# A change to a kernel

A Trainium2 kernel in raw Bass. Each change is traced through the code before it is run; then its result is given, and at the end why.

## The inputs

From the reference program:

~~~python
kernel_name = 'mk_pixart_seq_d2_seqx_r8_73e909'
~~~

The reference program's inputs, by name, type and shape:

~~~text
x: float32 [2, 512, 128]
ctx_1024: float32 [2, 77, 128]
cond_1024: float32 [2, 128]
L0_xcond_ln1_g: float32 [128]
L0_xcond_ln1_b: float32 [128]
L0_xcond_aff1_w: float32 [128, 256]
L0_xcond_aff1_b: float32 [256]
L0_xcond_ln2_g: float32 [128]
L0_xcond_ln2_b: float32 [128]
L0_xcond_aff2_w: float32 [128, 256]
L0_xcond_aff2_b: float32 [256]
L0_xcond_sa_qw: float32 [128, 128]
L0_xcond_sa_qb: float32 [128]
L0_xcond_sa_kw: float32 [128, 128]
L0_xcond_sa_kb: float32 [128]
L0_xcond_sa_vw: float32 [128, 128]
L0_xcond_sa_vb: float32 [128]
L0_xcond_sa_ow: float32 [128, 128]
L0_xcond_sa_ob: float32 [128]
L0_xcond_ca_qw: float32 [128, 128]
L0_xcond_ca_qb: float32 [128]
L0_xcond_ca_kw: float32 [128, 128]
L0_xcond_ca_kb: float32 [128]
L0_xcond_ca_vw: float32 [128, 128]
L0_xcond_ca_vb: float32 [128]
L0_xcond_ca_ow: float32 [128, 128]
L0_xcond_ca_ob: float32 [128]
L0_xcond_ffn_w1: float32 [128, 512]
L0_xcond_ffn_b1: float32 [512]
L0_xcond_ffn_w2: float32 [512, 128]
L0_xcond_ffn_b2: float32 [128]
L1_xcond_ln_gamma: float32 [128]
L1_xcond_ln_beta: float32 [128]
L1_xcond_Wq: float32 [128, 128]
L1_xcond_Wk: float32 [128, 128]
L1_xcond_Wv: float32 [128, 128]
L1_xcond_router_W: float32 [384, 3]
L1_xcond_router_b: float32 [3]
L1_xcond_e_w1: float32 [3, 384, 256]
L1_xcond_e_b1: float32 [3, 256]
L1_xcond_e_w2: float32 [3, 256, 128]
L1_xcond_e_b2: float32 [3, 128]
L1_xcond_gate_w1: float32 [384, 128]
L1_xcond_gate_b1: float32 [128]
L1_xcond_gate_w2: float32 [128, 128]
L1_xcond_gate_b2: float32 [128]
L1_xcond_out_w: float32 [128, 128]
L1_xcond_out_b: float32 [128]
~~~

## The kernel

This version passes the check below. Parts that the changes do not touch are left out, as marked.

~~~python
from contextlib import ExitStack
import concourse.bass as bass
from concourse import mybir
F32 = mybir.dt.float32
BF16 = mybir.dt.bfloat16
ALU = mybir.AluOpType
ACT = mybir.ActivationFunctionType
AX = mybir.AxisListType
B, L, D = 2, 512, 128
H, DH = 16, 8
LC = 77
DFF = 512
P = 128
QT = L // P
E, RH = 3, 256
RC = RH // P
NE = E * RC + 1
NF = DFF // P
EPS = 1e-5
SCALE = 1.0 / (DH ** 0.5)
SCALE1 = D ** -0.5
HEADS = 4
GROUPS = H // HEADS
PARTS = 3
Q_RUNS = [(0, 0, 3), (3, 1, 2), (5, 2, 1)]
K_RUNS = [(5, None, 1), (3, None, 2), (0, None, 3)]
STACK_DMAS = 16 * 3
STRIP_DMAS = 16 * 2
STACK = 6 * DH
STRIP = 64
VECTORS = [("ln1_g", 1), ("ln1_b", 1), ("aff1_b", 2), ("ln2_g", 1), ("ln2_b", 1), ("aff2_b", 2),
# ... lines 32 to 35 left out
EARLY = [("vec", sum(n for _, n in VECTORS)), ("aff1_w", 2 * D), ("sa_qw", D), ("sa_kw", D),
         ("sa_vw", D)]
LATE = [("ctxT", B * LC), ("ca_kw", D), ("ca_vw", D), ("Wk", D), ("WqT", D), ("Wv", D),
# ... lines 39 to 41 left out
def places(fields):
    at, out = 0, {}
    for name, n in fields:
        out[name] = at
        at += n
    return out, at
VEC_AT, _ = places(VECTORS)
EARLY_AT, EARLY_N = places(EARLY)
LATE_AT, LATE_N = places(LATE)
SELF, CROSS = 0, 1
TWO_ONES = 1 + 0x3F80 / 2 ** 23
EVENTS = (4 * QT, 4)
OPENING = 2
LEAD = 8
BLOCKS = [(kind, k) for k in range(H // 4) for kind in ("q", "k")]
BUILT = H // 4
FIRST = 4
K_SLOTS = (0, 1, 2, 0, 1, 0)
Q_SLOTS = (0, 0, 0, 1, 1, 2)
ROUND = (0, 1, "M", "M", 2, "V", 3, "M", "M")
WITH_V = ROUND.index("V")
RING = GROUPS
HIDDEN_RING = (3, 6)
CHUNKS = (NE - 1,) + tuple(range(NE - 1))
def plan():
    steps = []
    units = [(kind, b, g) for kind in (SELF, CROSS) for b in range(B) for g in range(GROUPS)]
    rounds = [(u, kt) for u in units for kt in range(QT if u[0] == SELF else 1)]
    todo = [(u, e) for u in units for e in range(EVENTS[u[0]])]
    due = {}
    reach = 2 * GROUPS
    def maxima(last_unit):
        if todo and units.index(todo[0][0]) < last_unit:
            u, e = todo.pop(0)
            steps.append(("maxima", u, e))
            if e == EVENTS[u[0]] - 1:
                steps.append(("split",) + u)
    def put(n, place, step):
        due.setdefault((n, place), []).append(step)
    fill = [("turn_in",), ("block", 4), ("block", 5), ("block", 6), ("block", 7), ("early_v", 0)]
    later = [("early_q",), ("early_k",), ("early_v", 1)]
    steps.append(("stack0",))
    maxima(1)
    for n in range(EVENTS[SELF] - 1):
        maxima(1)
        if n % 2 and fill:
            steps.append(fill.pop(0))
    maxima(2)
    maxima(2)
    steps.append(later.pop(0))
    steps.append(("mrows",) + units[0])
    for n in range(LEAD - 2):
        maxima(2)
        if n % 2 == 0 and later:
            steps.append(later.pop(0))
    steps.append(("stack1",))
    put(0, len(ROUND) - 1, ("ctx_k",))
    put(1, len(ROUND) - 1, ("ctx_v",))
    put(1, len(ROUND) - 1, ("stack_x",))
    put(3, 0, ("strips_q1",))
    put(7, 0, ("strips_k1",))
    for n, step in ((3, "small_ln"), (4, "small_hidden"), (7, "small_router")):
        put(n, len(ROUND) - 1, (step,))
    put(11, 0, ("strips_x",))
    for n in range(3):
        put(11 + n, len(ROUND) - 1, ("fold", n))
    for n, (unit, kt) in enumerate(rounds):
        kind, b, g = unit
        at = units.index(unit)
        last = kt == (QT if kind == SELF else 1) - 1
        if unit == (CROSS, 1, 0):
            steps.append(("values",) + rounds[n - 1] + (n - 1,))
            chain = [step for where in sorted(due) for step in due[where] if step[0] != "reach"]
            due.clear()
            gather, natural, normalise, turn, project, residual = chain
            def group_maxima():
                for _ in range(EVENTS[CROSS]):
                    maxima(len(units))
            steps.extend([gather, ("xblock", 0), ("xblock", 1), natural, normalise, ("xblock", 2)])
            group_maxima()
            steps.extend([turn, ("xblock", 3)])
            group_maxima()
            steps.extend([project, residual, ("xblock", 4), ("mrows", CROSS, 1, 0), ("xblock", 5), ("norm", 0, 0)])
            group_maxima()
            steps.extend([("mrows", CROSS, 1, 1), ("xblock", 6), ("xblock", 7), ("norm_back", 0, 0)])
            group_maxima()
            for c in range(NF):
                steps.append(("ffn1", 0, c))
                if c < 2:
                    steps.append(("mrows", CROSS, 1, GROUPS - 2 + c))
            for c in range(NF):
                put(n + c // 2, WITH_V - 1 + 2 * (c % 2), ("ffn2", 0, c))
            put(n + 2, 0, ("norm", 1, 0))
            put(n + 3, len(ROUND) - 1, ("norm_back", 1, 0))
        if kind == SELF and kt == 2 and units[at + 1][0] == SELF:
            put(n, WITH_V + 2, ("mrows",) + units[at + 1])
        if unit == (SELF, 1, GROUPS - 1):
            put(n, WITH_V + 2, ("mrows", CROSS, 0, kt))
        if last and g % 2 == 1:
            r = g // 2
            put(n + 1, WITH_V + 1, ("gather", kind, b, r))
            put(n + 2, 0 if kind == SELF else WITH_V + 1, ("natural", kind, b, r))
            put(n + 2, 1 if kind == SELF else WITH_V + 2, ("normalise", kind, b, r))
            if r == 1:
                put(n + 2, WITH_V + 2, ("turn", kind, b))
                put(n + 3, WITH_V - 1, ("project", kind, b))
                put(n + 3, WITH_V, ("residual", kind, b))
                if kind == SELF:
                    put(n + 3, len(ROUND) - 1, ("queries", b))
                    put(n + 4, 1, ("rests", b))
                    put(n + 5, len(ROUND) - 1, ("reach", (3 + b) * GROUPS))
                    if b == 0:
                        put(n + 7, len(ROUND) - 1, ("strips_q",))
        for place, token in enumerate(ROUND):
            for step in due.pop((n, place), []):
                if step[0] == "reach":
                    reach = step[1]
                else:
                    steps.append(step)
            if token == "M":
                maxima(reach)
            elif token == "V" and n and unit != (CROSS, 1, 0):
                steps.append(("values",) + rounds[n - 1] + (n - 1,))
            elif token == "V":
                pass
            else:
                steps.append(("scores", unit, kt, n, token))
                steps.append(("exps", unit, kt, n, token))
    steps += [("values",) + rounds[-1] + (len(rounds) - 1,), ("gather", CROSS, 1, 1)]
    steps += [("context", 0), ("natural", CROSS, 1, 1), ("hidden_x", 0, 0), ("normalise", CROSS, 1, 1)]
    steps += [("turn", CROSS, 1), ("hidden_x", 0, 1), ("context_probs", 0), ("project", CROSS, 1), ("residual", CROSS, 1)]
    steps += [("context_value", 0), ("norm", 0, 1)]
    steps += [("hidden_ev", 0, 0), ("router", 0), ("hidden_ev", 0, 1)]
    steps += hidden(0, 2, 3)
    steps += [("norm_back", 0, 1), ("router_probs", 0)]
    steps += hidden(0, 3, 4) + [("gate", 0)]
    steps += [("ffn1", 1, c) for c in range(NF)]
    steps += hidden(0, 4, 5) + [("expert", 0, 0)]
    steps += [("ffn2", 1, c) for c in range(NF)]
    steps += hidden(0, 5, 6) + [("tanh", 0), ("norm", 1, 1)] + hidden(0, 6, 7)
    steps += [("expert", 0, 1), ("norm_back", 1, 1), ("expert", 0, 2), ("context", 1), ("out", 0)]
    steps += [("hidden_x", 1, c) for c in range(3)] + [("context_probs", 1)]
    steps += [("hidden_x", 1, 3), ("context_value", 1), ("hidden_x", 1, 4), ("hidden_x", 1, 5)]
    steps += [("hidden_ev", 1, 0), ("router", 1), ("hidden_ev", 1, 1), ("hidden_ev", 1, 2), ("router_probs", 1)]
    steps += [("gate", 1), ("hidden_ev", 1, 3), ("expert", 1, 0), ("hidden_ev", 1, 4), ("tanh", 1), ("hidden_x", 1, 6)]
    steps += [("hidden_ev", 1, 5), ("expert", 1, 1), ("hidden_ev", 1, 6), ("expert", 1, 2), ("out", 1)]
    return steps
def hidden(b, first, end):
    return [(half, b, c) for c in range(first, end) for half in ("hidden_x", "hidden_ev")]
def counts(steps):
    seen, out = {}, []
    for s in steps:
        k = s[0]
        out.append(seen.get(k, 0))
        seen[k] = out[-1] + 1
    return out
def block_program(nc, x_nat, x_T, early, late, router_b, rows, out):
    steps = plan()
    nth = counts(steps)
    TURNS = {"mrows": "mT_out", "natural": "o_out", "turn": "oT_out", "project": "x_out",
             "queries": "rest_qx", "ctx_k": "kxf_out", "ctx_v": "v1_out", "small_ln": "ln_copied",
             "small_hidden": "hidden_copied", "small_router": "router_copied", "fold": "fold_out"}
    bank_reader, before = [], ("v_out", 2)
    for st, n in zip(steps, nth):
        bank_reader.append(before)
        if st == ("queries", 0):
            before = ("qxf_out", 1)
        elif st[0] in TURNS:
            before = (TURNS[st[0]], 1 if st[0] == "queries" else n + 1)
    event_at, ev = {}, 0
    for s in steps:
        if s[0] == "maxima":
            event_at[s[1:]] = ev
            ev += 1
# ... lines 216 to 220 left out
    ROUNDS = sum(s[0] == "scores" for s in steps) // HEADS
# ... lines 222 to 225 left out
    with ExitStack() as ctx:
        def sb(name, shape, dt=F32):
            return ctx.enter_context(nc.sbuf_tensor(name, shape, dt))
        def psum(name, shape, dt=F32):
            return ctx.enter_context(nc.psum_tensor(name, shape, dt))
        def sem(name):
            return ctx.enter_context(nc.semaphore(name))
# ... lines 233 to 251 left out
        QS = sb("QS", [P, B, H // 2, L], BF16)
        KS = sb("KS", [P, B, H // 2, L], BF16)
        QX = sb("QX", [P, B, H // 2, L], BF16)
        KX = sb("KX", [P, H // 2, B * LC], BF16)
# ... lines 256 to 265 left out
        VS = sb("VS", [P, B * QT, H, 32])
        VX = sb("VX", [LC, B, H, 32])
        PT = sb("PT", [P, 2, HEADS, L])
# ... lines 269 to 272 left out
        U = sb("U", [P, 2, L])
        rden = sb("rden", [P, 2, QT, 8])
        O = sb("O", [P, QT, D])
        OT = sb("OT", [P, L])
# ... lines 277 to 297 left out
        S = psum("S", [P, 3, 512])
        ST = psum("ST", [P, 3, 512])
        UP = psum("UP", [P, 512])
        MB = psum("MB", [P, 512])
        MB16 = MB[:, :].bitcast(BF16)
        def bank(b, i):
            n = 4 * b + i
            if n < 4:
                return ST[:, n, :] if n < 3 else S[:, 2, :]
            return [S[:, 0, :], S[:, 1, :], UP[:, :], MB[:, :]][n - 4]
        def block_bank(n):
            if n < FIRST:
                return [ST[:, 2, :], S[:, 2, :], ST[:, 0, :], MB[:, :]][n]
            return [ST[:, 1, :], ST[:, 2, :], ST[:, 0, :]][(n - FIRST) % 3]
        def mlp_bank(b, c):
            return S[:, c % 2, :] if b == 0 else bank(b, c)
        def mlp_out_bank(b):
            return S[:, 0, :] if b == 0 else bank(b, 3)
        def eh(b, c):
            return ehf[b][:, c * L:(c + 1) * L]
        def norm_bank(site, b, i):
            return S[:, i, :] if (site, b) == (1, 0) else bank(b, i)
        def hidden_bank(b, c):
            if b == 0:
                return bank(0, c % HIDDEN_RING[0])
            return [bank(1, 0), bank(1, 1), bank(0, 2), bank(0, 3), bank(0, 0), bank(0, 1)][c % HIDDEN_RING[1]]
        def expert_bank(b, e):
            return [bank(0, 3), bank(0, 1), bank(0, 2)][e] if b == 0 else [bank(1, 3), bank(1, 1), bank(0, 2)][e]
        def gate_bank(b):
            return bank(0, 3) if b == 0 else bank(1, 2)
        scr_q = nc.dram_tensor("scr_q", [B + 1, 6, P, L], BF16, kind="Internal").ap()
        scr_k = nc.dram_tensor("scr_k", [B, 6, P, L], BF16, kind="Internal").ap()
        scr_kx = nc.dram_tensor("scr_kx", [6, P, B * LC], BF16, kind="Internal").ap()
        def ve(name, i=0, n=1):
            at = EARLY_AT["vec"] + VEC_AT[name] + i
            return w_early[:, at:at + n]
        def we(name, i=0, n=D):
            at = EARLY_AT[name] + i * D
            return w_early[:, at:at + n]
        def wl(name, i=0, n=D):
            at = LATE_AT[name] + i * D
            return w_late[:, at:at + n]
        names = """ld_x0 ld_x1 ld_early ld_xT ld_late ld_small ident16_set ident_set consts ones_set vs_set late_set zeros_set
            selq_zero selk_zero selq_set selk_set kones_set
            aff_ready aff_out stats_out rstd_in rstd_out bn_out normed_out normT_ready xnT_out0 xnT_out1
            q_ready k_ready v_ready q1_out k1_out v_out q2_out k2_out rest_q rest_k q3_out k3_out
            block_ready block_act block_dve qf_ready qf_out split1
            stack_q0 stack_k0 strips_0 stack_q1 stack_k1 stack_qx0 stack_kx strips_1 strips_qx0 xblock_ready xblock_act
            ctx_ready ctx_v_ready kxf_out split_x strips_kx vx_out kT1_out v1_out
            ln_ready hidden_ready router_ready ln_copied hidden_copied router_copied
            mod_step mod2_step mod2_out small_out
            s_ready max_out mp1 mp2 mparts mrows_ready mT_out mrows_in0 mrows_in1
            st_ready exp_out u_ready u_out nat_ready rden_out o_out turn_ready oT_out
            proj_ready x_out qx_ready qx1_out qxf_out split_qx rest_qx qx2_out qx3_out
            n_ready n_stats n_aggr n_var n_rstd n_normed nT_ready nT_out0 nT_out1
            f_ready f_out f2_ready x3_out l_s_ready l_max l_sub l_exp l_sum l_rec l_p l_pT l_pT_out
            l_ev l_ev_out r_ready r_lg r_mx r_sub r_exp r_sum r_rec r_p
# ... lines 355 to 358 left out
        block = ctx.enter_context(nc.Block())
        def stack(eng, scr, dense, runs, done, parts):
            for at, first, times in runs:
                name, n = parts[times - 1 if first is None else first]
                eng.wait_ge(s[name], n)
                if first is None:
                    src = dense[:, 0:times, :]
                else:
                    src = dense[:, first:first + 1, :].to_broadcast([P, times, dense.shape[2]])
                eng.dma_start(scr[at:at + times].rearrange("i p t -> p i t"), src).then_inc(done, 16)
        def strips(eng, dst, scr, done, k0=0):
            for q in range(2):
                src = scr[:, 64 * q:64 * q + 64, :].rearrange("i (d k) t -> i d k t", d=DH)
                eng.dma_start(dst[STRIP * q:STRIP * q + STACK, k0:, :].rearrange("p k t -> p (k t)"),
                              src[:, :, k0:, :].rearrange("i d k t -> i d (k t)")).then_inc(done, 16)
        @block.sync
        def _(sp):
            sp.dma_start(xn[:, 0:QT, :], x_nat[:, 0:QT, :]).then_inc(s["ld_x0"], 16)
            sp.dma_start(w_early[:, :], early).then_inc(s["ld_early"], 16)
            sp.dma_start(xn[:, QT:B * QT, :], x_nat[:, QT:B * QT, :]).then_inc(s["ld_x1"], 16)
            sp.dma_start(w_late[:, :], late).then_inc(s["ld_late"], 16)
            sp.dma_start(xT[:, :, :], x_T).then_inc(s["ld_xT"], 16)
            sp.dma_start(rb_row[:, :], router_b).then_inc(s["ld_small"], 16)
            sp.dma_start(wide_rows[:, :, :], rows).then_inc(s["ld_small"], 16)
            for i, step in enumerate(steps):
                if step[0] == "mrows":
                    kind, b, g = step[1:]
                    n = nth[i]
                    sp.wait_ge(s["mT_out"], n + 1)
                    dst = QS if kind == SELF else QX
                    for q in range(2):
                        row = STRIP * q + STACK
                        sp.dma_start(dst[row:row + PARTS, b, 2 * g:2 * g + 2, :],
                                     mT[2 * PARTS * q:2 * PARTS * (q + 1), n % 2, :]
                                     ).then_inc(s[f"mrows_in{n % 2}"], 16)
                elif step[0] == "stack1":
                    stack(sp, scr_q[1], part1[:, 0, :, :], Q_RUNS, s["stack_q1"], [("split1", x) for x in (1, 3, 4)])
                    stack(sp, scr_k[1], part1[:, 1, :, :], K_RUNS, s["stack_k1"], [("split1", x) for x in (5, 7, 8)])
                elif step[0] == "strips_q1":
                    sp.wait_ge(s["stack_q1"], STACK_DMAS)
                    strips(sp, QS[:, 1, :, :], scr_q[1], s["strips_1"])
                elif step[0] == "strips_k1":
                    sp.wait_ge(s["late_set"], 1)
                    sp.wait_ge(s["stack_k1"], STACK_DMAS)
                    strips(sp, KS[:, 1, :, :], scr_k[1], s["strips_1"])
                elif step[0] == "stack_x":
                    stack(sp, scr_kx, partx[:, :, :], K_RUNS, s["stack_kx"], [("split_x", x) for x in (1, 3, 4)])
                elif step[0] == "strips_x":
                    sp.wait_ge(s["ones_set"], 2)
                    sp.wait_ge(s["stack_kx"], STACK_DMAS)
                    strips(sp, KX[:, :, :], scr_kx, s["strips_kx"])
            for b in range(B):
                for half in range(2):
                    sp.wait_ge(s["y_out"], 2 * b + half + 1)
                    sp.dma_start(out[b, half * L // 2:(half + 1) * L // 2, :].rearrange("(t p) d -> p t d", p=P),
                                 y[:, b, half * L // 2:(half + 1) * L // 2].rearrange("p (t d) -> p t d", d=D)
                                 ).then_inc(s["stored"], 16)
            sp.wait_ge(s["stored"], 2 * 16 * B)
        @block.gpsimd
        def _(pool):
            g = nc.gpsimd
            def select_ones(t, n, sem, pattern):
                pool.wait_ge(s["zeros_set"], n)
                g.affine_select(out=t, in_=t, compare_op=ALU.not_equal, fill=1.0, base=0, pattern=pattern,
                                channel_multiplier=1).then_inc(sem, 1)
# ... lines 424 to 429 left out
            def ones_columns(t, sem):
                v = t.rearrange("p a (r s j) c -> p (a r) s j c", s=2, j=HEADS)
                for sl in range(2):
                    g.memset(v[:, :, sl, :, 16 * sl + DH], 1.0).then_inc(sem, 1)
# ... lines 434 to 439 left out
            def parts_of(full, dense, sem, n):
                g.tensor_copy(dense[:, 0, :], full).then_inc(sem, 1)
                pool.wait_ge(sem, n + 1)
                g.tensor_tensor(full, full, dense[:, 0, :], ALU.subtract).then_inc(sem, 1)
                pool.wait_ge(sem, n + 2)
                g.tensor_copy(dense[:, 1, :], full).then_inc(sem, 1)
                pool.wait_ge(sem, n + 3)
                g.tensor_tensor(dense[:, 2, :], full, dense[:, 1, :], ALU.subtract).then_inc(sem, 1)
            for i, step in enumerate(steps):
                if step[0] == "split":
                    n = nth[i]
                    sl = n % RING
                    k, b, grp = step[1:]
                    pool.wait_ge(s["max_out"], event_at[(k, b, grp), EVENTS[k] - 1] + 1)
                    if n >= RING:
                        pool.wait_ge(s["mrows_ready"], n - RING + 1)
# ... lines 456 to 462 left out
                elif step[0] == "stack0":
                    stack(g, scr_q[0], part[:, 0, :, :], Q_RUNS, s["stack_q0"], [(x, 1) for x in ("q1_out", "q2_out", "q3_out")])
                    stack(g, scr_k[0], part[:, 1, :, :], K_RUNS, s["stack_k0"], [(x, 1) for x in ("k1_out", "k2_out", "k3_out")])
                    g.memset(KS[:, 0, BUILT:, :].bitcast(F32), TWO_ONES).then_inc(s["ones_set"], 1)
                    g.memset(KX[:, :, :].bitcast(F32), TWO_ONES).then_inc(s["ones_set"], 1)
                    g.memset(VS[:, 0:QT, :, :], 0.0).then_inc(s["vs_set"], 1)
                    pool.wait_ge(s["vs_set"], 1)
                    ones_columns(VS[:, 0:QT, :, :], s["vs_set"])
                    pool.wait_ge(s["ones_set"], 1)
                    pool.wait_ge(s["stack_q0"], STACK_DMAS)
                    strips(g, QS[:, 0, :, :], scr_q[0], s["strips_0"], BUILT)
                    pool.wait_ge(s["stack_k0"], STACK_DMAS)
                    strips(g, KS[:, 0, :, :], scr_k[0], s["strips_0"], BUILT)
                    g.memset(VS[:, QT:, :, :], 0.0).then_inc(s["vs_set"], 1)
                    g.memset(KS[:, 1, :, :].bitcast(F32), TWO_ONES).then_inc(s["late_set"], 1)
                    g.memset(VX[:, :, :, :], 0.0).then_inc(s["late_set"], 1)
                    pool.wait_ge(s["vs_set"], 4)
# ... lines 480 to 485 left out
                    parts_of(qkf[:, j, :], part1[:, j, :, :], s["split1"], 4 * j)
                elif step == ("queries", 0):
                    pool.wait_ge(s["qxf_out"], 1)
                    parts_of(rest[:, 0, :], part[:, 0, :, :], s["split_qx"], 0)
                    stack(g, scr_q[B], part[:, 0, :, :], Q_RUNS, s["stack_qx0"], [("split_qx", x) for x in (1, 3, 4)])
                elif step[0] == "strips_q":
                    m = mrows_nth[SELF, 1, 2]
                    pool.wait_ge(s[f"mrows_in{m % 2}"], 32 * (m // 2 + 1))
                    pool.wait_ge(s["stack_qx0"], STACK_DMAS)
                    strips(g, QX[:, 0, :, :], scr_q[B], s["strips_qx0"])
                elif step[0] == "ctx_k":
                    pool.wait_ge(s["kxf_out"], 1)
                    parts_of(restx[:, :], partx[:, :, :], s["split_x"], 0)
                elif step[0] == "small_router":
                    pool.wait_ge(s["router_copied"], 1)
                    for j in range(2):
                        last = g.tensor_scalar(aff[:, 1, j, :], smalls[:, B * j:B * j + B], ve("aff2_b", j), None, ALU.add)
                    last.then_inc(s["mod2_step"], 1)
                    pool.wait_ge(s["mod2_step"], 1)
# ... lines 505 to 509 left out
                    g.tensor_tensor(csa[:, 0:1], smalls[:, at:at + 1], ve("sa_ob"), ALU.add)
                    g.tensor_tensor(csa[:, 1:2], smalls[:, at + 1:at + 2], ve("ca_ob"), ALU.add)
                    at += 2
                    for b in range(B):
                        hp = smalls[:, at:at + B * NE].rearrange("p (c b) -> p c b", b=B)
                        g.tensor_tensor(hbias[:, 0:NE - 1, b], hp[:, 0:NE - 1, b], ve("e_b1", 0, NE - 1), ALU.add)
                        g.tensor_tensor(hbias[:, NE - 1:NE, b], hp[:, NE - 1:NE, b], ve("gate_b1"), ALU.add)
                    at += B * NE
                    g.tensor_copy(rbias[:, :, :], smalls[:, at:at + B * E].rearrange("p (b e) -> p b e", b=B)).then_inc(s["small_out"], 1)
                elif step[0] == "norm":
                    b = step[2]
                    pool.wait_ge(s["n_var"], nth[i] + 1)
                    g.tensor_tensor(rstd[:, b * QT:(b + 1) * QT], rstd[:, b * QT:(b + 1) * QT],
                                    half[:, b * QT:(b + 1) * QT], ALU.pow).then_inc(s["n_rstd"], 1)
        @block.tensor
        def _(pe):
            mm = nc.tensor.matmul
            pe.wait_ge(s["ld_early"], 16)
            cond = ve("cond", 0, B)
# ... lines 529 to 534 left out
            def warm():
                for _ in range(OPENING):
                    mm(UP[:, :], ident16[:, :], wide, start=True, stop=True)
            warm()
            def turn_in(b, dst):
                for t in range(QT):
                    pe.wait_ge(s["normed_out"], b * QT + t + 1)
                    last = nc.tensor.transpose(dst[:, t * P:(t + 1) * P], normed[:, b * QT + t, :], ident[:, :])
                last.then_inc(s["normT_ready"], 1)
            def project_v(b, dst):
                for t in range(QT):
                    last = mm(dst[:, t * P:(t + 1) * P], xnT[:, b, t * P:(t + 1) * P], we("sa_vw"), start=True, stop=True)
                last.then_inc(s["v_ready"], 1)
            turn_in(0, ST[:, 0, :])
# ... lines 549 to 552 left out
            def block_part(n, p):
                kind, k = BLOCKS[n]
                sel, j = (selq, 0) if kind == "q" else (selk, 1)
                return mm(block_bank(n), sel[:, p, k, :], part[:, j, p, :], start=(p == 0), stop=(p == PARTS - 1))
# ... lines 557 to 559 left out
            for p, (qs, ks) in enumerate((("q1_out", "k1_out"), ("q2_out", "k2_out"), ("q3_out", "k3_out"))):
                for j, done in enumerate((qs, ks)):
                    pe.wait_ge(s[done], 1)
                    for n in range(j, FIRST, 2):
                        last = block_part(n, p)
                        if p == PARTS - 1:
                            last.then_inc(s["block_ready"], 1)
            def maxima(unit, e):
                kind, b, g = unit
                n = event_at[unit, e]
                if n < 3:
                    pe.wait_ge(*((s["rest_q"], 1), (s["rest_k"], 1), (s["block_dve"], 1))[n])
                if kind == SELF and b == 0 and g >= GROUPS // 2:
                    pe.wait_ge(s["strips_0"], 2 * STRIP_DMAS)
                elif kind == SELF and b == 0:
                    pe.wait_ge(s["block_dve"], 1)
                    pe.wait_ge(s["block_act"], 4 * g + 2 * (e // 2 % 2) + 1)
                elif kind == SELF:
                    pe.wait_ge(s["strips_1"], 2 * STRIP_DMAS)
                elif b == 0:
                    pe.wait_ge(s["strips_qx0"], STRIP_DMAS)
                    pe.wait_ge(s["strips_kx"], STRIP_DMAS)
                else:
                    pe.wait_ge(s["xblock_act"], g + 1)
                    pe.wait_ge(s["max_out"], event_at["xblock", 2 * g + 1] + 1)
                if n >= 3:
                    pe.wait_ge(s["max_out"], n - 2)
                p = e % 2
                r = slice(STRIP * p, STRIP * p + STACK)
                if kind == SELF:
                    i, jj = e // 4, e // 2 % 2
                    last = mm(S[:, n % 3, :], QS[r, b, 2 * g + jj, i * P:(i + 1) * P],
                              KS[r, b, 2 * g + jj, :], start=True, stop=True)
                else:
                    for t in range(2):
                        for jj in range(2):
                            q0 = (2 * (e // 2) + t) * P
                            last = mm(S[:, n % 3, (2 * t + jj) * LC:(2 * t + jj + 1) * LC],
                                      QX[r, b, 2 * g + jj, q0:q0 + P], KX[r, 2 * g + jj, b * LC:(b + 1) * LC],
                                      start=True, stop=True)
                last.then_inc(s["s_ready"], 1)
            def scores(unit, kt, n, j):
                kind, b, g = unit
                if n == 0:
                    pe.wait_ge(s["block_act"], len(BLOCKS) - 1)
                if n == CROSS_1:
                    pe.wait_ge(s["xblock_act"], GROUPS)
                m = mrows_nth[unit]
                pe.wait_ge(s[f"mrows_in{m % 2}"], 32 * (m // 2 + 1))
                k = HEADS * n + j
                if k >= 3:
                    pe.wait_ge(s["exp_out"], k - 2)
                r = slice(STRIP * (j % 2), STRIP * (j % 2) + STACK + PARTS)
                block = 2 * g + j // 2
                if kind == SELF:
# ... lines 615 to 619 left out
            def values(unit, kt, n):
# ... lines 621 to 625 left out
                if first:
# ... lines 627 to 630 left out
                    if kind == CROSS:
                        pe.wait_ge(s["vx_out"], 2)
                        if b == 1:
                            pe.wait_ge(s["xblock_act"], GROUPS)
                pe.wait_ge(s["exp_out"], HEADS * (n + 1))
                for j in range(HEADS):
# ... lines 637 to 644 left out
            for i, step in enumerate(steps):
# ... lines 646 to 663 left out
                elif kind == "xblock":
# ... lines 665 to 669 left out
                    else:
# ... lines 671 to 675 left out
                        else:
                            pe.wait_ge(s["xblock_act"], k // 2 - 1)
                    for p, out in enumerate(("qx1_out", "qx2_out", "qx3_out")):
                        if k == 0:
                            pe.wait_ge(s[out], 1)
                        last = mm(dst, selq[:, p, k, :], part[:, 0, p, :], start=(p == 0), stop=(p == PARTS - 1))
                    last.then_inc(s[done], 1)
                elif kind == "turn_in":
                    turn_in(1, UP[:, :])
# ... lines 685 to 763 left out
                elif kind == "norm":
                    site, b = step[1:]
                    if site == 0:
                        pe.wait_ge(s["x_out"], residual_nth[CROSS, b] + 1)
                        if b == 0:
                            pe.wait_ge(s["exp_out"], HEADS * CROSS_1)
# ... lines 770 to 782 left out
                elif kind == "ffn1":
                    b, c = step[1:]
                    if c == 0:
                        pe.wait_ge(s[f"nT_out{b}"], 1)
                        if b == 0:
                            pe.wait_ge(s["max_out"], len(event_at))
                    elif b == 0 and c >= 2:
                        pe.wait_ge(s["f_out"], c - 1)
# ... lines 791 to 855 left out
        def _(act):
            a = nc.scalar.activation
            def first_part(ps, bias, dense, out_sem):
                a(dense, ps, ACT.Identity, bias=bias).then_inc(out_sem, 1)
# ... lines 860 to 867 left out
            def values_out(b, ps):
                act.wait_ge(s["v_ready"], b + 1)
                act.wait_ge(s["vs_set"], 3 * b + 3)
                dst = VS[:, b * QT:(b + 1) * QT, :, :].rearrange("p a (r s j) c -> p (a r) s j c", s=2, j=HEADS)
                src = ps.rearrange("p (ar s j d) -> p ar s j d", s=2, j=HEADS, d=DH)
                for sl in range(2):
                    nc.scalar.copy(dst[:, :, sl, :, 16 * sl:16 * sl + DH], src[:, :, sl, :, :]).then_inc(s["v_out"], 1)
            act.wait_ge(s["q_ready"], 1)
            first_part(S[:, 0, :], ve("sa_qb"), part[:, 0, 0, :], s["q1_out"])
# ... lines 877 to 882 left out
            def block_out(n, ready):
                kind, k = BLOCKS[n]
                act.wait_ge(s["block_ready"], ready)
                if kind == "q":
                    a(QS[:, 0, k, :], block_bank(n), ACT.Identity).then_inc(s["block_act"], 1)
                else:
                    a(KS[:, 0, k, :], block_bank(n), ACT.Identity, bias=kones[:, :]).then_inc(s["block_act"], 1)
            block_out(0, 1)
            block_out(2, 2)
            act.wait_ge(s["kones_set"], 1)
            block_out(3, 4)
            for i, step in enumerate(steps):
# ... lines 895 to 905 left out
                elif kind == "xblock" and step[1] % 2 == 0:
                    k = step[1]
                    act.wait_ge(s["xblock_ready"], k // 2 + 1)
                    nc.scalar.copy(QX[:, 1, k, :], ST[:, 2, :] if k // 2 % 2 == 0 else UP[:, :]).then_inc(s["xblock_act"], 1)
                elif kind == "turn_in":
                    act.wait_ge(s["normT_ready"], 2)
# ... lines 912 to 923 left out
                elif kind == "ctx_v":
# ... lines 925 to 928 left out
                    for sl in range(2):
                        nc.scalar.copy(dst[:, :, sl, :, 16 * sl:16 * sl + DH], src[:, :, sl, :, :]).then_inc(s["vx_out"], 1)
                    nc.scalar.copy(v1[:, :, :], MB[0:LC, B * D:2 * B * D].rearrange("p (b d) -> p b d", b=B)).then_inc(s["v1_out"], 1)
                elif kind == "small_ln":
# ... lines 933 to 959 left out
                elif kind == "queries":
# ... lines 961 to 964 left out
                    else:
                        act.wait_ge(s["stack_qx0"], STACK_DMAS)
                        first_part(MB[:, :], ve("ca_qb"), part[:, 0, 0, :], s["qx1_out"])
                elif kind == "norm_back":
# ... lines 969 to 976 left out
                elif kind == "ffn1":
                    b, c = step[1:]
                    act.wait_ge(s["f_ready"], b * NF + c + 1)
                    a(hT[:, b, c, :], mlp_bank(b, c), ACT.Gelu, bias=ve("ffn_b1", c)).then_inc(s["f_out"], 1)
                elif kind == "context":
                    b = step[1]
                    act.wait_ge(s["l_sub"], b + 1)
                    a(s1[:, b, :, :], s1[:, b, :, :], ACT.Exp, scale=SCALE1).then_inc(s["l_exp"], 1)
                elif kind == "context_probs":
                    b = step[1]
                    act.wait_ge(s["l_pT"], b + 1)
                    nc.scalar.copy(p1T[:, b, :], bank(b, 3)[0:LC, :]).then_inc(s["l_pT_out"], 1)
                elif kind == "context_value":
                    b = step[1]
                    act.wait_ge(s["l_ev"], b + 1)
# ... lines 992 to 996 left out
                elif kind == "hidden_ev":
                    b, at = step[1:]
                    c = CHUNKS[at]
                    act.wait_ge(s["e_ready"], nth[i] + 1)
                    a(eh(b, c), hidden_bank(b, at), ACT.Silu, bias=hbias[:, c, b:b + 1]).then_inc(s["e_out"], 1)
                elif kind == "fold" and step[1] < 2:
                    at, n = 4 * step[1], min(4, E * RC - 4 * step[1]) * D
                    act.wait_ge(s["fold_ready"], step[1] + 1)
                    nc.scalar.copy(wl("e_w2", at, n), MB[:, 0:n]).then_inc(s["fold_out"], 1)
                elif kind == "norm" and step[1] == 1:
                    b = step[2]
                    act.wait_ge(s["n_stats"], nth[i] + 1)
                    nc.scalar.copy(xn[:, b * QT:(b + 1) * QT, :], norm_bank(1, b, 0).rearrange("p (t d) -> p t d", d=D)).then_inc(s["x3_nat"], 1)
                elif kind == "tanh":
                    b = step[1]
                    act.wait_ge(s["gate_sum"], b + 1)
                    a(gT[:, b, :], gT[:, b, :], ACT.Tanh, scale=0.5).then_inc(s["gate_out"], 1)
        @block.vector
        def _(dve):
# ... lines 1016 to 1019 left out
            for slot, p in enumerate(Q_SLOTS):
                v.tensor_copy(slot_of(selq, p, slot), dense_columns(ident16)).then_inc(s["selq_set"], 1)
            v.tensor_reduce(kones[:, :], ident16[:, :].rearrange("p (q c) -> p q c", q=2)[:, :, STACK:STACK + PARTS],
                            AX.XY, ALU.add).then_inc(s["kones_set"], 1)
            def moments_in(b):
                dve.wait_ge(s[f"ld_x{b}"], 16)
                for t in range(b * QT, (b + 1) * QT):
                    v.bn_stats(stats[:, t, :], xn[:, t, :]).then_inc(s["bn_out"], 1)
                for t in range(b * QT, (b + 1) * QT):
                    dve.wait_ge(s["bn_out"], t + 1)
                    last = v.bn_aggr(mv[:, t, :], stats[:, t, :])
                last.then_inc(s["stats_out"], 1)
                dve.wait_ge(s["stats_out"], b + 1)
                v.tensor_scalar(rstd[:, b * QT:(b + 1) * QT], mv[:, b * QT:(b + 1) * QT, 1], EPS, None, ALU.add).then_inc(s["rstd_in"], 1)
            def normalise_in(b):
                dve.wait_ge(s["rstd_out"], b + 1)
                for t in range(b * QT, (b + 1) * QT):
                    v.tensor_scalar(normed[:, t, :], xn[:, t, :], mv[:, t, 0:1], rstd[:, t:t + 1],
                                    ALU.subtract, ALU.mult).then_inc(s["normed_out"], 1)
# ... lines 1039 to 1043 left out
            def later_parts(ps, bias, dense, rem, n, outs):
                first, r, second, third = [s[x] for x in outs]
                dve.wait_ge(first, n)
                v.scalar_tensor_tensor(rem, ps, bias, dense[:, 0, :], ALU.add, ALU.subtract).then_inc(r, 1)
                dve.wait_ge(r, n)
                v.tensor_copy(dense[:, 1, :], rem).then_inc(second, 1)
                dve.wait_ge(second, n)
                v.tensor_tensor(dense[:, 2, :], rem, dense[:, 1, :], ALU.subtract).then_inc(third, 1)
# ... lines 1052 to 1060 left out
            dve.wait_ge(s["kones_set"], 1)
            v.tensor_scalar(KS[:, 0, 0, :], block_bank(1), kones[:, :], None, ALU.add).then_inc(s["block_dve"], 1)
            for i, step in enumerate(steps):
                kind = step[0]
                if kind == "maxima":
# ... lines 1066 to 1072 left out
                    else:
                        c = 2 * (e // 2)
                        v.tensor_reduce(negm[:, slot, c:c + 2, e % 2, :],
                                        S[:, n % 3, 0:4 * LC].rearrange("p (t jj k) -> p t jj k", t=2, jj=2), AX.X,
                                        ALU.max, negate=True).then_inc(s["max_out"], 1)
                elif kind == "xblock" and step[1] % 2:
                    n = event_at[step]
                    dve.wait_ge(s["s_ready"], n + 1)
                    v.tensor_copy(QX[:, 1, step[1], :], S[:, n % 3, :]).then_inc(s["max_out"], 1)
                elif kind == "normalise":
                    n = nth[i]
# ... lines 1084 to 1087 left out
                    dve.wait_ge(s["rden_out"], n + 1)
                    if r == 0 and n >= 2:
                        dve.wait_ge(s["turn_ready"], n // 2)
                    for sl in range(2):
# ... lines 1092 to 1098 left out
                    n = nth[i]
                    dve.wait_ge(s["proj_ready"], n + 1)
                    if n == 0:
                        dve.wait_ge(s["ld_xT"], 16)
                        dve.wait_ge(s["small_out"], 1)
                    v.scalar_tensor_tensor(xT[:, b, :], MB[:, :], csa[:, k:k + 1], xT[:, b, :], ALU.add, ALU.add).then_inc(s["x_out"], 1)
                elif step == ("rests", 1):
                    later_parts(MB[:, :], ve("ca_qb"), part[:, 0, :, :], rest[:, 0, :], 1,
                                ("qx1_out", "rest_qx", "qx2_out", "qx3_out"))
                elif kind == "norm":
                    site, b = step[1:]
                    n = nth[i]
                    dve.wait_ge(s["n_ready"], n + 1)
                    for t in range(QT):
                        last = v.bn_stats(stats[:, b * QT + t, :], norm_bank(site, b, 0)[:, t * P:(t + 1) * P])
                    last.then_inc(s["n_stats"], 1)
                    dve.wait_ge(s["n_stats"], n + 1)
                    for t in range(QT):
                        last = v.bn_aggr(mv[:, b * QT + t, :], stats[:, b * QT + t, :])
                    last.then_inc(s["n_aggr"], 1)
                    dve.wait_ge(s["n_aggr"], n + 1)
                    v.tensor_scalar(rstd[:, b * QT:(b + 1) * QT], mv[:, b * QT:(b + 1) * QT, 1], EPS, None, ALU.add).then_inc(s["n_var"], 1)
                elif kind == "norm_back":
                    site, b = step[1:]
                    dve.wait_ge(s["n_rstd"], norm_nth[site, b] + 1)
                    if site:
                        dve.wait_ge(s["x3_nat"], b + 1)
                    for t in range(QT):
                        k = b * QT + t
                        src = xn[:, k, :] if site else norm_bank(site, b, 0)[:, t * P:(t + 1) * P]
                        last = v.tensor_scalar(normed[:, k, :], src, mv[:, k, 0:1],
                                               rstd[:, k:k + 1], ALU.subtract, ALU.mult)
                    last.then_inc(s["n_normed"], 1)
                elif kind == "ffn2" and step[2] == NF - 1:
                    b = step[1]
                    dve.wait_ge(s["f2_ready"], b + 1)
                    v.scalar_tensor_tensor(xT[:, b, :], mlp_out_bank(b), ve("ffn_b2"), xT[:, b, :], ALU.add, ALU.add).then_inc(s["x3_out"], 1)
                elif kind == "context":
                    b = step[1]
                    sc = bank(b, 2)[:, 0:QT * LC].rearrange("p (t k) -> p t k", t=QT)
# ... lines 1139 to 1208 left out
def e_w1(wl, c, part):
    if c == E * RC:
        return wl("gate_w1", part)
    return wl("e_w1", (part * E + c // RC) * RC + c % RC)
def router_w(w_late, part):
    at = LATE_AT["router_W"] + part * E
    return w_late[:, at:at + E]
def slot_of(sel, p, slot):
    return sel[:, p, :, :].rearrange("p k (q c) -> p k q c", q=2)[:, :, :, slot * DH:(slot + 1) * DH]
def dense_columns(ident16):
    return ident16[:, :].rearrange("p (q d k) -> p k q d", q=2, d=DH)
def last_round(steps, gather):
    _, kind, b, r = gather
    return max(s[3] for s in steps if s[0] == "values" and s[1] == (kind, b, 2 * r + 1))
def modulation(dve, v, s, aff, lnA, lnB, ps, ve, site, bias, g, bb, out_sem):
    for i in range(2):
        last = v.tensor_scalar(aff[:, site, i, :], ps[:, B * i:B * i + B], ve(bias, i), None, ALU.add)
    last.then_inc(s["mod_step"], 1)
    dve.wait_ge(s["mod_step"], 2 * site + 1)
    v.tensor_scalar(lnA[:, site, :], aff[:, site, 0, :], ve(g), None, ALU.mult)
    v.tensor_scalar(lnB[:, site, :], aff[:, site, 0, :], ve(bb), None, ALU.mult).then_inc(s["mod_step"], 1)
    dve.wait_ge(s["mod_step"], 2 * site + 2)
    v.tensor_tensor(lnB[:, site, :], lnB[:, site, :], aff[:, site, 1, :], ALU.add).then_inc(out_sem, 1)
def kernel(**inputs):
# ... lines 1233 to 1243 left out
    def wide(w):
        n = w.shape[0] // P
        return w.reshape(n, P, -1).transpose(1, 0, 2).reshape(P, -1)
# ... lines 1247 to 1261 left out
    args = [nc.dram_tensor(k, v.shape, mybir.dt.from_np(v.dtype), kind="ExternalInput").ap() for k, v in feeds.items()]
    out = nc.dram_tensor("out_T", (B, L, D), F32, kind="ExternalOutput").ap()
# ... lines 1264 to 1267 left out
~~~

## The check

Each version is built for the chip and then run in the instruction-level simulator with its race detector on. The run must end, and the outputs must be finite and agree with the reference within bounds. A version can fail by a data race, a semaphore race, a deadlock, NaN or inf, wrong values, a read of memory that it has not written, or a refusal by the build. The simulator fills memory that was never written with NaN and refuses most reads of bytes that still belong to an earlier tile.

## Change 1, to the kernel above

~~~diff
--- before.py
+++ after.py
@@ -98,8 +98,8 @@
     put(0, len(ROUND) - 1, ("ctx_k",))
     put(1, len(ROUND) - 1, ("ctx_v",))
     put(1, len(ROUND) - 1, ("stack_x",))
-    put(3, 0, ("strips_q1",))
-    put(7, 0, ("strips_k1",))
+    put(3, 0, ("strips1", 0))
+    put(7, 0, ("strips1", 1))
     for n, step in ((3, "small_ln"), (4, "small_hidden"), (7, "small_router")):
         put(n, len(ROUND) - 1, (step,))
     put(11, 0, ("strips_x",))
@@ -123,8 +123,11 @@
             group_maxima()
             steps.extend([project, residual, ("xblock", 4), ("mrows", CROSS, 1, 0), ("xblock", 5), ("norm", 0, 0)])
             group_maxima()
-            steps.extend([("mrows", CROSS, 1, 1), ("xblock", 6), ("xblock", 7), ("norm_back", 0, 0)])
-            group_maxima()
+            steps.extend([("moments", 0, 0), ("mrows", CROSS, 1, 1), ("xblock", 6), ("xblock", 7), ("centre", 0, 0)])
+            for _ in range(EVENTS[CROSS] - 1):
+                maxima(len(units))
+            steps.append(("norm_back", 0, 0))
+            maxima(len(units))
             for c in range(NF):
                 steps.append(("ffn1", 0, c))
                 if c < 2:
@@ -132,7 +135,9 @@
             for c in range(NF):
                 put(n + c // 2, WITH_V - 1 + 2 * (c % 2), ("ffn2", 0, c))
             put(n + 2, 0, ("norm", 1, 0))
-            put(n + 3, len(ROUND) - 1, ("norm_back", 1, 0))
+            put(n + 2, 0, ("moments", 1, 0))
+            put(n + 3, 4, ("centre", 1, 0))
+            put(n + 3, 4, ("norm_back", 1, 0))
         if kind == SELF and kt == 2 and units[at + 1][0] == SELF:
             put(n, WITH_V + 2, ("mrows",) + units[at + 1])
         if unit == (SELF, 1, GROUPS - 1):
@@ -170,16 +175,16 @@
     steps += [("values",) + rounds[-1] + (len(rounds) - 1,), ("gather", CROSS, 1, 1)]
     steps += [("context", 0), ("natural", CROSS, 1, 1), ("hidden_x", 0, 0), ("normalise", CROSS, 1, 1)]
     steps += [("turn", CROSS, 1), ("hidden_x", 0, 1), ("context_probs", 0), ("project", CROSS, 1), ("residual", CROSS, 1)]
-    steps += [("context_value", 0), ("norm", 0, 1)]
+    steps += [("context_value", 0), ("norm", 0, 1), ("moments", 0, 1)]
     steps += [("hidden_ev", 0, 0), ("router", 0), ("hidden_ev", 0, 1)]
     steps += hidden(0, 2, 3)
-    steps += [("norm_back", 0, 1), ("router_probs", 0)]
+    steps += [("centre", 0, 1), ("norm_back", 0, 1), ("router_probs", 0)]
     steps += hidden(0, 3, 4) + [("gate", 0)]
     steps += [("ffn1", 1, c) for c in range(NF)]
     steps += hidden(0, 4, 5) + [("expert", 0, 0)]
     steps += [("ffn2", 1, c) for c in range(NF)]
-    steps += hidden(0, 5, 6) + [("tanh", 0), ("norm", 1, 1)] + hidden(0, 6, 7)
-    steps += [("expert", 0, 1), ("norm_back", 1, 1), ("expert", 0, 2), ("context", 1), ("out", 0)]
+    steps += hidden(0, 5, 6) + [("tanh", 0), ("norm", 1, 1), ("moments", 1, 1)] + hidden(0, 6, 7)
+    steps += [("expert", 0, 1), ("centre", 1, 1), ("expert", 0, 2), ("norm_back", 1, 1), ("context", 1), ("out", 0)]
     steps += [("hidden_x", 1, c) for c in range(3)] + [("context_probs", 1)]
     steps += [("hidden_x", 1, 3), ("context_value", 1), ("hidden_x", 1, 4), ("hidden_x", 1, 5)]
     steps += [("hidden_ev", 1, 0), ("router", 1), ("hidden_ev", 1, 1), ("hidden_ev", 1, 2), ("router_probs", 1)]
@@ -342,7 +347,7 @@
             aff_ready aff_out stats_out rstd_in rstd_out bn_out normed_out normT_ready xnT_out0 xnT_out1
             q_ready k_ready v_ready q1_out k1_out v_out q2_out k2_out rest_q rest_k q3_out k3_out
             block_ready block_act block_dve qf_ready qf_out split1
-            stack_q0 stack_k0 strips_0 stack_q1 stack_k1 stack_qx0 stack_kx strips_1 strips_qx0 xblock_ready xblock_act
+            stack_q0 stack_k0 strips_0 stack_q1 stack_k1 stack_qx0 stack_kx strips_1_0 strips_1_1 strips_qx0_0 strips_qx0_1 xblock_ready xblock_act
             ctx_ready ctx_v_ready kxf_out split_x strips_kx vx_out kT1_out v1_out
             ln_ready hidden_ready router_ready ln_copied hidden_copied router_copied
             mod_step mod2_step mod2_out small_out
@@ -366,11 +371,11 @@
                 else:
                     src = dense[:, first:first + 1, :].to_broadcast([P, times, dense.shape[2]])
                 eng.dma_start(scr[at:at + times].rearrange("i p t -> p i t"), src).then_inc(done, 16)
-        def strips(eng, dst, scr, done, k0=0):
+        def strips(eng, dst, scr, done, k0=0, k1=H // 2):
             for q in range(2):
                 src = scr[:, 64 * q:64 * q + 64, :].rearrange("i (d k) t -> i d k t", d=DH)
-                eng.dma_start(dst[STRIP * q:STRIP * q + STACK, k0:, :].rearrange("p k t -> p (k t)"),
-                              src[:, :, k0:, :].rearrange("i d k t -> i d (k t)")).then_inc(done, 16)
+                eng.dma_start(dst[STRIP * q:STRIP * q + STACK, k0:k1, :].rearrange("p k t -> p (k t)"),
+                              src[:, :, k0:k1, :].rearrange("i d k t -> i d (k t)")).then_inc(done, 16)
         @block.sync
         def _(sp):
             sp.dma_start(xn[:, 0:QT, :], x_nat[:, 0:QT, :]).then_inc(s["ld_x0"], 16)
@@ -394,13 +399,13 @@
                 elif step[0] == "stack1":
                     stack(sp, scr_q[1], part1[:, 0, :, :], Q_RUNS, s["stack_q1"], [("split1", x) for x in (1, 3, 4)])
                     stack(sp, scr_k[1], part1[:, 1, :, :], K_RUNS, s["stack_k1"], [("split1", x) for x in (5, 7, 8)])
-                elif step[0] == "strips_q1":
+                elif step[0] == "strips1":
+                    k = step[1] * GROUPS
                     sp.wait_ge(s["stack_q1"], STACK_DMAS)
-                    strips(sp, QS[:, 1, :, :], scr_q[1], s["strips_1"])
-                elif step[0] == "strips_k1":
+                    strips(sp, QS[:, 1, :, :], scr_q[1], s[f"strips_1_{step[1]}"], k, k + GROUPS)
                     sp.wait_ge(s["late_set"], 1)
                     sp.wait_ge(s["stack_k1"], STACK_DMAS)
-                    strips(sp, KS[:, 1, :, :], scr_k[1], s["strips_1"])
+                    strips(sp, KS[:, 1, :, :], scr_k[1], s[f"strips_1_{step[1]}"], k, k + GROUPS)
                 elif step[0] == "stack_x":
                     stack(sp, scr_kx, partx[:, :, :], K_RUNS, s["stack_kx"], [("split_x", x) for x in (1, 3, 4)])
                 elif step[0] == "strips_x":
@@ -492,7 +497,8 @@
                     m = mrows_nth[SELF, 1, 2]
                     pool.wait_ge(s[f"mrows_in{m % 2}"], 32 * (m // 2 + 1))
                     pool.wait_ge(s["stack_qx0"], STACK_DMAS)
-                    strips(g, QX[:, 0, :, :], scr_q[B], s["strips_qx0"])
+                    for k in (0, GROUPS):
+                        strips(g, QX[:, 0, :, :], scr_q[B], s[f"strips_qx0_{k // GROUPS}"], k, k + GROUPS)
                 elif step[0] == "ctx_k":
                     pool.wait_ge(s["kxf_out"], 1)
                     parts_of(restx[:, :], partx[:, :, :], s["split_x"], 0)
@@ -516,7 +522,7 @@
                         g.tensor_tensor(hbias[:, NE - 1:NE, b], hp[:, NE - 1:NE, b], ve("gate_b1"), ALU.add)
                     at += B * NE
                     g.tensor_copy(rbias[:, :, :], smalls[:, at:at + B * E].rearrange("p (b e) -> p b e", b=B)).then_inc(s["small_out"], 1)
-                elif step[0] == "norm":
+                elif step[0] == "moments":
                     b = step[2]
                     pool.wait_ge(s["n_var"], nth[i] + 1)
                     g.tensor_tensor(rstd[:, b * QT:(b + 1) * QT], rstd[:, b * QT:(b + 1) * QT],
@@ -575,9 +581,9 @@
                     pe.wait_ge(s["block_dve"], 1)
                     pe.wait_ge(s["block_act"], 4 * g + 2 * (e // 2 % 2) + 1)
                 elif kind == SELF:
-                    pe.wait_ge(s["strips_1"], 2 * STRIP_DMAS)
+                    pe.wait_ge(s[f"strips_1_{g // 2}"], 2 * STRIP_DMAS)
                 elif b == 0:
-                    pe.wait_ge(s["strips_qx0"], STRIP_DMAS)
+                    pe.wait_ge(s[f"strips_qx0_{g // 2}"], STRIP_DMAS)
                     pe.wait_ge(s["strips_kx"], STRIP_DMAS)
                 else:
                     pe.wait_ge(s["xblock_act"], g + 1)
@@ -1003,7 +1009,7 @@
                     at, n = 4 * step[1], min(4, E * RC - 4 * step[1]) * D
                     act.wait_ge(s["fold_ready"], step[1] + 1)
                     nc.scalar.copy(wl("e_w2", at, n), MB[:, 0:n]).then_inc(s["fold_out"], 1)
-                elif kind == "norm" and step[1] == 1:
+                elif kind == "moments" and step[1] == 1:
                     b = step[2]
                     act.wait_ge(s["n_stats"], nth[i] + 1)
                     nc.scalar.copy(xn[:, b * QT:(b + 1) * QT, :], norm_bank(1, b, 0).rearrange("p (t d) -> p t d", d=D)).then_inc(s["x3_nat"], 1)
@@ -1105,7 +1111,7 @@
                 elif step == ("rests", 1):
                     later_parts(MB[:, :], ve("ca_qb"), part[:, 0, :, :], rest[:, 0, :], 1,
                                 ("qx1_out", "rest_qx", "qx2_out", "qx3_out"))
-                elif kind == "norm":
+                elif kind == "moments":
                     site, b = step[1:]
                     n = nth[i]
                     dve.wait_ge(s["n_ready"], n + 1)
@@ -1118,7 +1124,7 @@
                     last.then_inc(s["n_aggr"], 1)
                     dve.wait_ge(s["n_aggr"], n + 1)
                     v.tensor_scalar(rstd[:, b * QT:(b + 1) * QT], mv[:, b * QT:(b + 1) * QT, 1], EPS, None, ALU.add).then_inc(s["n_var"], 1)
-                elif kind == "norm_back":
+                elif kind == "centre":
                     site, b = step[1:]
                     dve.wait_ge(s["n_rstd"], norm_nth[site, b] + 1)
                     if site:
~~~

### Trace

1. The diff, hunk by hunk.
- `plan`: `strips_q1`/`strips_k1` become `("strips1", 0)` at round 3 and `("strips1", 1)` at round 7.
- `plan`, before CROSS batch 1: `moments` and `centre` are added for (0,0), and the last `group_maxima` is written out with `norm_back` before its fourth event.
- `plan`: (1,0) gets `moments` at (n+2, 0), and `centre` and `norm_back` at (n+3, 4) instead of (n+3, 8).
- `plan`, tail: `moments` and `centre` for (0,1) and (1,1). `expert(0,2)` moves ahead of `norm_back(1,1)`.
- Names: `strips_1` and `strips_qx0` each become two semaphores.
- `strips` gains `k1`.
- SP: `strips1` moves half of QS[:,1] and half of KS[:,1].
- Pool: QX[:,0] moves in two halves. The `pow` on `rstd` runs at `moments`.
- PE: `maxima` waits on half `g // 2`.
- ACT: the `xn` copy runs at `moments`.
- DVE: statistics run at `moments`, normalisation at `centre`.

2. Slices. `H // 2` is 8 and `GROUPS` is 4, so k is 0 or 4 and the slices are 0:4 and 4:8, covering all eight blocks. Destination `[48, 4*512]` and source `[6, 8, 4*512]` have equal counts, and k,t stay mergeable: the `BUILT` calls already slice 4:8 with the same rearrangement. Those calls and the KX call get `k1 = 8`, so they are unchanged.

3. Strip counts. One `strips` call issues two DMAs, giving 32. `strips1` calls it for QS and KS, so `strips_1_0` ends at 64, as does `strips_1_1`. PE waits `2 * STRIP_DMAS` = 64, which is the full total, so no partial mix of engine completions can meet it. `strips_qx0_0` and `strips_qx0_1` each end at 32, against a wait of `STRIP_DMAS` = 32. These close on the totals.

4. Does each reader wait for its own half? `maxima` reads block `2*g + jj`. For g = 0 this is 0,1; g = 1: 2,3 (half 0); g = 2: 4,5; g = 3: 6,7 (half 1). `g // 2` gives 0,0,1,1. `scores` reads `2*g + j//2`, the same blocks, later on the same PE queue, and behind `mrows_in`, which depends on that unit's maxima. QX batch 0 has the same mapping. No reader outruns its half on the printed lines; 615-619 are left out.

5. Can the earlier K strips meet the memset or unfilled scratch? SP waits `late_set >= 1` (the KS[:,1] memset comes first in Pool order), `stack_q1` at 48 and `stack_k1` at 48. SP issued both stacks at `stack1`, before round 0, and those need only `split1` up to 8 from Pool. Rows written are 0-47 and 64-111; `mrows` writes 48-53 and 112-117. Disjoint.

6. Can PE need a strip that SP has queued too late? Events: 16 for unit 0, then 8 of unit 1 before the rounds. With four per round, unit 1 ends in round 1, unit 2 covers 2-5, unit 3 covers 6-9, unit 4 (SELF,1,0) 10-13, unit 5 14-17, unit 6 18-21, unit 7 22-25. Both strip steps (3 and 7) come before round 10. `strips_q` is at round 22, and unit 8 starts at round 26. SP at round 3 waits only for work from before round 0. No cycle arises.

7. Does the changed schedule still build? At (CROSS,1,0), round 36, the six-way unpack of `chain` reads `due` before the new puts, and the `strips1` entries were popped long before. Sixteen CROSS batch 1 events are left: 4+4+4, then 3 and 1. The fourth still appends its split. The order of `maxima` among themselves and against `xblock` 5 and 7 is kept, so `event_at` keeps its values; its remaining lines 216-220 are left out.

8. Counters. The order of `norm` is (0,0), (1,0), (0,1), (1,1). `moments`, `centre` and `norm_back` follow the same order, so `nth[i]` for `moments` is 0,1,2,3. The DVE wait `n_ready >= nth+1`, Pool's `n_var >= nth+1` and ACT's `n_stats >= nth+1` point at the same site as before. `centre` uses `norm_nth[site, b] + 1`; its definition is left out, and `norm` steps still exist unchanged to build it.

9. The (0,0) sequence for a cycle. PE: `norm`, four maxima, mrows, xblock 6, 7, three maxima, `norm_back`, one maxima. DVE: four maxima, moments, xblock 7, centre, maxima. Pool: split (CROSS,1,2), then `pow`. That split waits on the third group's maxima, which DVE runs before moments, and on `mrows_ready` 14-4+1 = 11, already reached by CROSS batch 0. DVE centre waits on Pool's `n_rstd`, Pool on DVE's `n_var` from moments. PE reaches `norm_back` only after supplying xblock 7. The cycle does not close.

10. Is the normalised PSUM data still intact at the later reads? `norm_bank(0,0,0)` is ST[:,0]; i = 1 is ST[:,1]. Between `norm` and `centre`, maxima write S, and xblock 6 writes UP (6//2 % 2 = 1), xblock 7 writes S. Nothing printed touches ST 0 or 1. Even xblock 4, before `norm`, uses ST[:,2]. The next scores in ST come after `ffn1`, which waits on `nT_out0`, and that follows `n_normed`. So ST[:,0] has been read by then. The transpose in `norm_back` sits among lines left out.

11. (1,0): n+2 = 38, n+3 = 39. The data is in S[:,0]; `ffn2` for c = 0..3 sits in rounds 36 and 37, and no maxima remain. ACT waits `n_stats` before copying S[:,0] to `xn`, so it does not read the bank beside `bn_stats`. `centre` waits `x3_nat >= b + 1`: (1,0) gives 1, (1,1) gives 2. At round 39 `norm_back` now stands before values, natural (place 6) and normalise (place 7); those use UP, MB and `O`, while printed normalisation work touches S, `xn`, `mv`, `rstd`, `normed`. `centre` is inserted first at place 4, so PE's turn cannot wait on a later DVE step.

12. Reuse of `stats`, `mv`, `rstd`, `normed` for a batch. The second site's moments follow the first site's centre on DVE, and `n_ready` for site 1 comes after `ffn1`/`ffn2`, which needed `nT_out`, and so PE's transposes of `normed`. Ordered as before.

13. The tail. DVE order stays expert(0,1), centre(1,1), expert(0,2). On PE, expert(0,2) now precedes `norm_back(1,1)`. `expert_bank(0,2)` is bank(0,2) = ST[:,2]; `norm_bank(1,1,·)` is S[:,0] and S[:,1]. Different banks, and the expert product does not use batch 1's norm. `context(1)` and `hidden_x(1,0)` still come after `norm_back`.

14. Weighing. New names `strips_1_0`, `strips_1_1`, `strips_qx0_0`, `strips_qx0_1` are all declared. An unseen line still naming `strips_1` would fail at build, but nothing printed shows one. The riskiest new access is PE's early read of half of QS/KS batch 1, closed by `pe.wait_ge(s[f"strips_1_{g // 2}"], 2 * STRIP_DMAS)` with a full total of 64. The next is the delayed read of ST[:,0] in `moments`, closed by the bank list in step 10. The forecast is a pass.

Verdict before the run: it passes the check (chance of passing: 88 in 100).

### Result

The version passed the check. It also gave the right result on a Trainium2 chip.

## Why change 1 passed

A near version failed with a semaphore race:

~~~text
SemaphoreRace: PE (I-948) waits for semaphore $153 strips_1 >= 64, which can be met by SP (I-84) (incremented it to 16), SP (I-85) (incremented it to 32), SP (I-88) (incremented it to 48), SP (I-89) (incremented it to 64) and also by SP (I-94) (incremented it to 80), SP (I-95) (incremented it to 96), SP (I-98) (incremented it to 112), SP (I-99) (incremented it to 128): on hardware the wait may pass after either.
~~~

From that version to this one:

~~~diff
--- before.py
+++ after.py
@@ -348,5 +348,5 @@
             q_ready k_ready v_ready q1_out k1_out v_out q2_out k2_out rest_q rest_k q3_out k3_out
             block_ready block_act block_dve qf_ready qf_out split1
-            stack_q0 stack_k0 strips_0 stack_q1 stack_k1 stack_qx0 stack_kx strips_1 strips_qx0 xblock_ready xblock_act
+            stack_q0 stack_k0 strips_0 stack_q1 stack_k1 stack_qx0 stack_kx strips_1_0 strips_1_1 strips_qx0_0 strips_qx0_1 xblock_ready xblock_act
             ctx_ready ctx_v_ready kxf_out split_x strips_kx vx_out kT1_out v1_out
             ln_ready hidden_ready router_ready ln_copied hidden_copied router_copied
@@ -403,8 +403,8 @@
                     k = step[1] * GROUPS
                     sp.wait_ge(s["stack_q1"], STACK_DMAS)
-                    strips(sp, QS[:, 1, :, :], scr_q[1], s["strips_1"], k, k + GROUPS)
+                    strips(sp, QS[:, 1, :, :], scr_q[1], s[f"strips_1_{step[1]}"], k, k + GROUPS)
                     sp.wait_ge(s["late_set"], 1)
                     sp.wait_ge(s["stack_k1"], STACK_DMAS)
-                    strips(sp, KS[:, 1, :, :], scr_k[1], s["strips_1"], k, k + GROUPS)
+                    strips(sp, KS[:, 1, :, :], scr_k[1], s[f"strips_1_{step[1]}"], k, k + GROUPS)
                 elif step[0] == "stack_x":
                     stack(sp, scr_kx, partx[:, :, :], K_RUNS, s["stack_kx"], [("split_x", x) for x in (1, 3, 4)])
@@ -499,5 +499,5 @@
                     pool.wait_ge(s["stack_qx0"], STACK_DMAS)
                     for k in (0, GROUPS):
-                        strips(g, QX[:, 0, :, :], scr_q[B], s["strips_qx0"], k, k + GROUPS)
+                        strips(g, QX[:, 0, :, :], scr_q[B], s[f"strips_qx0_{k // GROUPS}"], k, k + GROUPS)
                 elif step[0] == "ctx_k":
                     pool.wait_ge(s["kxf_out"], 1)
@@ -582,7 +582,7 @@
                     pe.wait_ge(s["block_act"], 4 * g + 2 * (e // 2 % 2) + 1)
                 elif kind == SELF:
-                    pe.wait_ge(s["strips_1"], 2 * STRIP_DMAS * (g // 2 + 1))
+                    pe.wait_ge(s[f"strips_1_{g // 2}"], 2 * STRIP_DMAS)
                 elif b == 0:
-                    pe.wait_ge(s["strips_qx0"], STRIP_DMAS * (g // 2 + 1))
+                    pe.wait_ge(s[f"strips_qx0_{g // 2}"], STRIP_DMAS)
                     pe.wait_ge(s["strips_kx"], STRIP_DMAS)
                 else:
~~~

The easiest place to break was the split of the batch 1 strips into halves. `strips1` issues four DMAs per half, each adding 16. `maxima` now waits on `s[f"strips_1_{g // 2}"], 2 * STRIP_DMAS`, which is 64 and the full total of that semaphore, so no other DMA can supply part of the count.

In the near version both halves incremented `strips_1`, and PE waited for 64 for the first half. The message lists I-84, I-85, I-88 and I-89 taking it to 64, and I-94, I-95, I-98 and I-99 taking it on to 128. Nothing holds the second four back until PE has passed its wait or until the first four have landed, so they could fill the 64 while a first-half DMA had not landed. The rule comes from the message. The Trainium skill's DMA page agrees: completion is not FIFO per issuing engine, and transfers in flight on one semaphore can satisfy a wait early.

`strips_qx0` had the same shape, with PE waiting for `STRIP_DMAS * (g // 2 + 1)`, 32 for the first half out of 64. The message does not name it; that it would have been reported next is likely, not run. Here each `strips_qx0_` semaphore ends at 32, the value awaited.

The trace in hindsight. The forecast was right. Step 3 decided it: 64 against a full total of 64, and 32 against 32, "so no partial mix of engine completions can meet it". Step 4 supplied the matching half: g 0 and 1 use blocks 0 to 3, g 2 and 3 use 4 to 7. One detail of step 5 is false: `mrows` writes `dst[row:row + PARTS, ...]` with `PARTS` = 3, so rows 48-50 and 112-114, not 48-53 and 112-117; those rows still lie outside 0-47 and 64-111, so its finding of disjoint rows holds. The recount agrees on strips needed only at round 10, on round 36 for (CROSS,1,0), and on sixteen events left. Steps 4, 7, 8 and 10 leaned on left-out lines (the tail of `scores`, the `event_at` lines, `norm_nth`, the transposes in `norm_back`). The pass settles those for the checker, and settles the doubt in step 14 about an unseen use of `strips_1`; the correct chip run shows no harm there.

To carry over. When a batch of DMAs is split so that a reader may start on its first part, check that each part has its own semaphore and that the wait equals that semaphore's full total, or that the later part's increments are ordered after the wait or after the first part's increments. Otherwise a partial count on a shared semaphore can be met by the later part's increments.
